# A change to a kernel

A Trainium2 kernel in raw Bass. Each change is traced through the code before it is run; then its result is given, and at the end why.

## The inputs

From the reference program:

~~~python
kernel_name = 'mk_xattn_ffn_d2_seqx_r4_1098a2'
~~~

The reference program's inputs, by name, type and shape:

~~~text
x: float32 [2, 1024, 256]
ctx_1024: float32 [2, 77, 256]
mask_Bx1x1xS2_ff0: float32 [2, 1, 1, 77]
mask_1x1xSxS2_ik0: int32 [1, 1, 1024, 77]
L0_xattn_cq_w: float32 [256, 256]
L0_xattn_cq_b: float32 [256]
L0_xattn_ck_w: float32 [256, 256]
L0_xattn_ck_b: float32 [256]
L0_xattn_cv_w: float32 [256, 256]
L0_xattn_cv_b: float32 [256]
L0_xattn_co_w: float32 [256, 256]
L0_xattn_co_b: float32 [256]
L0_xattn_co_g: float32 [256]
L0_xattn_co_be: float32 [256]
L0_xattn_sq_w: float32 [256, 256]
L0_xattn_sq_b: float32 [256]
L0_xattn_sk_w: float32 [256, 256]
L0_xattn_sk_b: float32 [256]
L0_xattn_sv_w: float32 [256, 256]
L0_xattn_sv_b: float32 [256]
L0_xattn_so_w: float32 [256, 256]
L0_xattn_so_b: float32 [256]
L0_xattn_so_g: float32 [256]
L0_xattn_so_be: float32 [256]
L0_xattn_fi_w: float32 [256, 1024]
L0_xattn_fi_b: float32 [1024]
L0_xattn_fo_w: float32 [1024, 256]
L0_xattn_fo_b: float32 [256]
L0_xattn_fo_g: float32 [256]
L0_xattn_fo_be: float32 [256]
L0_ffn_router_w: float32 [8, 256]
L0_ffn_w1: float32 [256, 2048]
L0_ffn_w2: float32 [2048, 256]
L1_xattn_Wq: float32 [256, 256]
L1_xattn_bq: float32 [256]
L1_xattn_Wk: float32 [256, 256]
L1_xattn_bk: float32 [256]
L1_xattn_Wv: float32 [256, 256]
L1_xattn_bv: float32 [256]
L1_xattn_Wo: float32 [256, 256]
L1_xattn_bo: float32 [256]
L1_xattn_prefix_k: float32 [16, 10, 16]
L1_xattn_prefix_v: float32 [16, 10, 16]
L1_ffn_fast_b: float32 [16, 16]
L1_ffn_w_fc: float32 [1024, 256]
L1_ffn_w_proj: float32 [256, 1024]
L1_ffn_u: float32 [1024, 16]
L1_ffn_v: float32 [16, 256]
L1_ffn_gate: float32 []
~~~

## The kernel

This version passes the check below. Parts that the changes do not touch are left out, as marked.

~~~python
from contextlib import ExitStack
import numpy as np
import concourse.bass as bass
from concourse import mybir
F32 = mybir.dt.float32
F32R = mybir.dt.float32r
BF16 = mybir.dt.bfloat16
I32 = mybir.dt.int32
ALU = mybir.AluOpType
ACT = mybir.ActivationFunctionType
AX = mybir.AxisListType.X
B, S, D, H = 2, 1024, 256, 16
DH = D // H
KD = D // 128
SC = 77
NP = 10
SC1 = SC + NP
F = 1024
MF = F // 128
E, W = 8, 256
R = 16
T = B * S // 128
BT = 4
N = BT * 128
TB = S // 128
BLOCKS = TB // BT
QT_PER_HEAD = S // 128
KP = 96
NH = B * H
VW = DH + 1
EPS = 1e-5
# ... lines 32 to 40 stand in the diff
    "LN0": dict(tr=1, tok=1),
    "QP": dict(tr=KD),
# ... lines 43 to 148 left out
    order, before = parsed(ORDER_A)
# ... lines 150 to 155 left out
def schedule_c():
    order, before = parsed(ORDER_C)
# ... lines 158 to 186 left out
    before(("RK", 0), ("GT", 1))
# ... lines 188 to 194 stand in the diff
        self.base, total = {}, credit
        for part, n in self.per.items():
            self.base[part] = total
            total += n * self.TRIPS[part]
        self.total = total
class Tally:
    def __init__(self, part, i=0):
        self.part, self.i, self.n = part, i, {}
    def at(self, s, n):
        return self.i * s.per[self.part] + max(s.base[self.part] + n, s.credit)
    def value(self, s):
        return self.at(s, self.n.get(s, 0))
    def next(self, s, m=1):
        self.n[s] = self.n.get(s, 0) + m
        return self.value(s)
    def back(self, s, lag):
        return self.at(s, self.n.get(s, 0) - lag)
    def slot(self, s, ring):
        before = s.base[self.part] - s.credit
        if isinstance(self.i, int):
            before += self.i * s.per[self.part]
        else:
            assert s.per[self.part] % ring == 0
        return (before + self.n.get(s, 0)) % ring
# ... lines 219 to 223 left out
    def close(self, *signals):
        for s in signals:
            assert self.n.get(s, 0) == s.per[self.part], (self.part, s.sem, self.n.get(s, 0), s.per[self.part])
# ... lines 227 to 243 left out
        last = max(range(k * BT, (k + 1) * BT), key=lambda t: self.counts[name, t][s])
        return self.after(s, name, last)
def build(nc, A, out):
    ctx = ExitStack()
    with ctx:
        place = {}
        def sb(name, shape, dt=F32):
            t = ctx.enter_context(nc.sbuf_tensor(name, shape, dt))
            place[name] = nc.sbuf_base - int(np.prod(shape[1:])) * (2 if dt == BF16 else 4)
            return t
        def over(name, shape, dt, where, skip=0):
            return nc.alloc_sbuf_tensor_at(name, shape, dt, offset=place[where] + 4 * skip)
        def ps(name, shape, dt=F32):
            return ctx.enter_context(nc.psum_tensor(name, shape, dt))
        def sem(name):
            return ctx.enter_context(nc.semaphore(name))
        X = sb("X", [128, T, D])
# ... lines 261 to 273 stand in the diff
        fifo = sb("fifo", [128, 2 * 2048])
# ... lines 275 to 284 left out
        VSW = sb("VSW", [128, H, 32])
        KBW = sb("KBW", [128, CHUNK_HEADS * SC1])
# ... lines 287 to 290 left out
        rows = {n: rows_a[:, j, :] for j, n in enumerate(names_a)}
# ... lines 292 to 296 left out
        identb = sb("identb", [128, 128], BF16)
# ... lines 298 to 308 left out
        wfc = xT3[:, :, :, :].rearrange("p b k n -> p (b k n)").rearrange("p (m d) -> p m d", m=MF)
        wproj = xT2[:, :, :, :].rearrange("p b k n -> p (b k n)").rearrange("p (m d) -> p m d", m=KD)
        QT = sb("QT", [128, KD, N])
# ... lines 312 to 315 left out
        OSB = sb("OSB", [128, 512])
        CA = sb("CA", [128, D])
        CAT = sb("CAT", [128, KD, 128])
# ... lines 319 to 324 stand in the diff
        hidH = over("hidH", [128, MF, N], F32R, "shared", 8192)
        hidL = over("hidL", [128, MF, N], F32R, "fifo")
# ... lines 327 to 331 left out
        MW = sb("MW", [128, 8, D])
# ... lines 333 to 338 stand in the diff
        small = sb("small", [128, 512])
# ... lines 340 to 357 left out
        pr, pw, eq, hot1, hot2, at, tmp = (v.rearrange("p (t e) -> p t e", e=E)
# ... lines 359 to 366 left out
        nm = small[:, 304:320].rearrange("p (r q) -> p r q", r=2)
        nres = small[:, 320:328]
# ... lines 369 to 375 stand in the diff
        kT1 = xTb[:, :, B * SC:2 * B * SC]
# ... lines 377 to 388 left out
        TN = OSB[:, 256:512]
        SQB = [v[:, :, :].rearrange("p r d -> p (r d)") for v in (HB, TOKM)]
        SCR = ps("SCR", [128, 4, 512])
        TR = ps("TR", [128, 2, 512])
        OUT = ps("OUT", [128, 2, 512])
# ... lines 394 to 400 stand in the diff
        x1_dram = nc.dram_tensor("x1", [128, T, D], F32)
        d_ctx, d_kv, d_low, d_tern, d_const, d_x, d_aw, d_cw, d_mask, d_prefix, d_fifo, d_moe, d_m2, \
            d_pieces, d_late, d_zero = (sem(n) for n in (
# ... lines 404 to 407 left out
        order_a, order_c = schedule_a(), schedule_c()
# ... lines 409 to 414 left out
        sc_full = Signal(sem("scores_full"), 1, **count("sc"))
# ... lines 416 to 436 left out
        d_ys = [sem(f"expert_out_stored_{r}") for r in range(2)]
# ... lines 438 to 478 stand in the diff
            with nc.allow_non_contiguous_dma(reason="biases and small transposed loads"):
                sp.dma_start(ctxs, A["ctx_1024"].rearrange("b s d -> s b d")).then_inc(d_ctx, 16)
                for dst, n in ((ck, "L0_xattn_ck_w"), (cv, "L0_xattn_cv_w"), (wk, "L1_xattn_Wk"), (wv, "L1_xattn_Wv")):
                    sp.dma_start(dst, r4(A[n])).then_inc(d_kv, 16)
                for dst, n in ((cols["ck_b"], "L0_xattn_ck_b"), (cols["bk"], "L1_xattn_bk")):
                    sp.dma_start(dst[:, :], col(A[n])).then_inc(d_kv, 16)
# ... lines 485 to 504 left out
                def load_biases(row_names, col_names, done):
                    for n in row_names:
                        sp.dma_start(rows[n], row(A["L1_xattn_bo" if n == "bo" else "L0_xattn_" + n])).then_inc(done, 16)
# ... lines 508 to 511 left out
                for dst, n in ((so, "L0_xattn_so_w"), (wq, "L1_xattn_Wq"), (wo, "L1_xattn_Wo")):
                    sp.dma_start(dst[:, :, :], r4(A[n])).then_inc(d_cw, 16)
# ... lines 514 to 519 stand in the diff
                        sp.wait_ge(tok_ready.sem, tl.after(tok_ready, "PN", t))
                        sp.dma_start(x1_dram[:, b * TB + t, :], TOK[:, t % 2, :]).then_inc(d_x1[t % 2], 16)
                    def store_pieces(k):
                        for e in range(2 * KD):
# ... lines 524 to 581 stand in the diff
                    sp.dma_start(TOKS[:, k % BLOCKS * BT:(k % BLOCKS + 1) * BT, :],
# ... lines 583 to 620 left out
        def _(pe):
# ... lines 622 to 639 left out
            def transposes(dst, srcs, ident=identf, width=128):
                for n, s in enumerate(srcs):
                    m, p = s.shape[1], s.shape[0]
                    ins = nc.tensor.transpose(dst[0:m, n * width:n * width + p], s, ident[0:p, 0:p])
                return ins
# ... lines 645 to 720 left out
                    def values(t):
                        self.copied("T", t)
                        bank = tr_bank(tl)
                        for h in range(H):
                            g, c = h % 4, h // 4
                            place = h % 8 // 2 * 4 + h // 8 * 2 + h % 2
                            ins = nc.tensor.matmul(bank[32 * g:32 * g + 32, c * 128:(c + 1) * 128], VSW[0:KP, h, :],
                                                   PTS[0:KP, place, :], start=True, stop=True)
                        ins.then_inc(tr_full.sem, 1)
# ... lines 730 to 734 left out
                        pe.wait_ge(out_done.sem, tl.after(out_done, "OT", t))
# ... lines 736 to 748 left out
            for b in range(B):
# ... lines 750 to 760 left out
                def self_values(t):
                    at.copied("LT", t)
                    at.token_major(xTb, sv, t, range(KD))
# ... lines 764 to 865 stand in the diff
                        .then_inc(out_full.sem, 1)
# ... lines 867 to 967 left out
        def _(act):
# ... lines 969 to 1007 left out
                    act.wait_ge(sc_done.sem, tl.after(sc_done, "S", t))
# ... lines 1009 to 1016 left out
                def values(t):
                    bank = emptied(tl)
                    nc.scalar.activation(OSB[:, :], bank, ACT.Copy).then_inc(tr_done.sem, 1)
# ... lines 1020 to 1023 left out
            for b in range(B):
                tl = Tally("a", b)
                def self_qk(k):
                    act.wait_ge(d_pieces, b * (BLOCKS * 4 * 16) + (k * 4 * 16 + DC))
                    for e in range(2 * KD):
                        bank = emptied(tl)
# ... lines 1030 to 1053 stand in the diff
                nc.scalar.activation(XN[:, m, :], wfc[:, m, :], ACT.Abs, accum_out=wscale[:, 0, m:m + 1])
            for m in range(KD):
                ins = nc.scalar.activation(TOKS[:, m * BT:(m + 1) * BT, :],
# ... lines 1057 to 1069 stand in the diff
                for hf in range(2):
                    bank = emptied(tl)
                    nc.scalar.activation(projT[:, 4 * hf:4 * hf + 4, m * 128:(m + 1) * 128],
                                         bank.rearrange("p (c n) -> p c n", c=4), ACT.Copy).then_inc(tr_done.sem, 1)
# ... lines 1074 to 1100 left out
        def _(dve):
            steps = [0]
            def link(ins):
                steps[0] += 1
                ins.then_inc(s_dve, 1)
                dve.wait_ge(s_dve, steps[0])
            class Chain:
                def __init__(self, i, per):
                    self.i, self.per, self.n, self.at = i, per, 0, steps[0]
                def __call__(self, ins):
                    self.n += 1
                    ins.then_inc(s_dve, 1)
                    dve.wait_ge(s_dve, self.i * self.per + (self.at + self.n))
                def close(self, trips):
                    assert self.n == self.per, self.n
                    steps[0] += self.per * trips
# ... lines 1117 to 1179 left out
            def links(order, **per_step):
                return sum(per_step.get(s[0], 0) for s in order)
# ... lines 1182 to 1204 left out
            def pass_start(tl, small_keys, small_values):
                dve.wait_ge(tr_done.sem, tl.value(tr_done))
                nc.vector.tensor_copy(KBW[:, 0:small_keys.shape[1]], small_keys)
# ... lines 1208 to 1214 stand in the diff
                    dve.wait_ge(d_x1[t % 2], b * (TB // 2 * 16) + (t // 2 * 16 + DC))
                    if t >= 2:
                        left(tl, "LT", t - 2)
# ... lines 1218 to 1229 stand in the diff
                    bank = filled(tl)
# ... lines 1231 to 1233 left out
                tl.walk(order_a, groups, attention(tl, chain, SC) | {
                    "VW": lambda: pass_start(tl, KB0[:, b, :], VS0[0:KP, b, :, :]), "LS": lambda t: moments(tl, chain, X[:, b * TB + t, :]), "LN0": input_norm,
# ... lines 1236 to 1274 stand in the diff
            link(nc.vector.tensor_scalar(sc[:, MF:], sc[:, MF:], 1.0 / F, 1e-5, ALU.mult, ALU.max))
# ... lines 1276 to 1322 stand in the diff
                ins = nc.vector.tensor_scalar(diag[:, m, :], identf[:, :], wscale[:, 0, MF + m:MF + m + 1], None, ALU.mult)
            ins.then_inc(diag_ready, 1)
            tl = Tally("w")
            for k in range(KD):
                for hf in range(2):
                    bank = filled(tl)
# ... lines 1329 to 1335 stand in the diff
                chain = Chain(0, links(order_c, SO=1, SN=2, FO=1, FN=5, GT=17, RK=11, CB=3, S=1, OT=1, PJ=1, FC=MF, FP=1))
# ... lines 1337 to 1431 left out
                    normalised(tl, chain, ("PJ", t), X[:, t, :], TOK[:, t % 2, :]).then_inc(tok_ready.sem, 1)
# ... lines 1433 to 1448 left out
        def _(pool):
            steps = [0]
            def link(ins):
                steps[0] += 1
                ins.then_inc(s_pool, 1)
                pool.wait_ge(s_pool, steps[0])
            for s in (sc_full, sc_done, ln_stats, aux_full, aux_done, pc_ready, l_ready, st_full, st_done, pv_full, pv_done):
                pool.sem_inc(s.sem, s.credit)
            for s in (d_pieces, *d_x1, *d_out, *d_oh):
                pool.sem_inc(s, DC)
            nc.gpsimd.memset(identf[:, :], 0.0)
# ... lines 1460 to 1465 stand in the diff
            nc.gpsimd.memset(VS0[:, :, :, :], 0.0)
# ... lines 1467 to 1470 left out
            for vs in (VS0, VS1):
                nc.gpsimd.memset(vs[:, :, :, DH:VW], 1.0).then_inc(c_ready.sem, 1)
            link(nc.gpsimd.affine_select(out=blockmask[:, :], in_=blockmask[:, :], compare_op=ALU.is_ge, fill=0.0,
                                         base=0, pattern=[[-DH, 128 // DH]], channel_multiplier=1))
            link(nc.gpsimd.affine_select(out=blockmask[:, :], in_=blockmask[:, :], compare_op=ALU.is_ge, fill=0.0,
                                         base=DH - 1, pattern=[[DH, 128 // DH]], channel_multiplier=-1))
# ... lines 1477 to 1495 left out
                def close(self, trips):
                    assert self.n == self.per, self.n
                    steps[0] += self.per * trips
# ... lines 1499 to 1527 left out
            def head_values(n, j):
                nc.gpsimd.tensor_copy(VH[:, j % 2, :, 0:VW], VX[:, n, :, :]).then_inc(vh_ready.sem, 1)
            def split(tl, chain, r):
                pool.wait_ge(sq_done.sem, tl.next(sq_done, QT_PER_HEAD))
                v = nm[:, r, :]
                chain(nc.gpsimd.tensor_copy(ms[:, r, 0:8], v))
                chain(nc.gpsimd.tensor_tensor(nres, v, ms[:, r, 0:8], ALU.subtract))
                chain(nc.gpsimd.tensor_copy(ms[:, r, 8:16], nres))
                nc.gpsimd.tensor_tensor(ms[:, r, 16:24], nres, ms[:, r, 8:16], ALU.subtract).then_inc(m_split.sem, 1)
                pool.wait_ge(m_split.sem, tl.next(m_split))
            pool.wait_ge(out_done.sem, out_done.base["b0"])
            tl = Tally("b0")
            chain = Chain(0, 6)
            for j in range(2):
                head_values(j, j)
# ... lines 1543 to 1577 stand in the diff
            tl = Tally("c")
# ... lines 1579 to 1617 left out
    for name, value in inputs.items():
# ... lines 1619 to 1627 left out
~~~

## The check

Each version is built for the chip and then run in the instruction-level simulator with its race detector on. The run must end, and the outputs must be finite and agree with the reference within bounds. A version can fail by a data race, a semaphore race, a deadlock, NaN or inf, wrong values, a read of memory that it has not written, or a refusal by the build. The simulator fills memory that was never written with NaN and refuses most reads of bytes that still belong to an earlier tile. The race detector takes semaphore waits and drains, with what follows from them, as order. Queue order serves between TensorE's matmuls and transposes, except in the row-tile case below; on another engine it does not order a compute instruction's write after an earlier compute instruction's read, whatever the distance. It also counts as data races, when nothing orders them, two engines on one PSUM bank and 32-partition quadrant, reads included; two matmuls from different row tiles of one tiling mode into one bank and quadrant; and two Pool instructions in which different Q7 cores both read or both write the same 16 partitions, the cores being counted from each operand's start partition. A wait on an engine's compute instruction covers its earlier compute instructions. Most reads of SBUF or PSUM bytes last written under another tensor's name are refused, padding included.

## Change 1, to the kernel above

~~~diff
--- before.py
+++ after.py
@@ -32,9 +32,9 @@
 DC = 16
 CHUNK_HEADS = 4
 NCH = H // CHUNK_HEADS
-QROWS = 6 * DH
+QROWS = 3 * DH
 NS = 2 * TB + E - 1
-UNROLL = 4
+SLOTS = 4
 STEP = {
     "VW": dict(vsw=1),
     "LS": dict(ln=1),
@@ -188,7 +188,7 @@
     before(("RK", 1), ("QP", 0))
     return order
 class Signal:
-    TRIPS = {"setup": 1, "a": B, "b0": 1, "b": NH // UNROLL - 1, "blast": 1, "w": 1, "c": 1}
+    TRIPS = {"setup": 1, "a": B, "b0": 1, "b": 1, "w": 1, "c": 1}
     def __init__(self, sem, credit=0, **per):
         self.sem, self.credit = sem, credit
         self.per = {part: per.get(part, 0) for part in self.TRIPS}
@@ -261,13 +261,14 @@
         shared = sb("shared", [128, 3 * 4096])
         VX = shared[:, 0:NH * 8 * VW].rearrange("p (n k d) -> p n k d", n=NH, k=8)
         o = NH * 8 * VW
-        PC = shared[:, o:o + 3072].bitcast(BF16).rearrange("p (e c n) -> p e c n", e=4, c=3)
         PTB = shared[:, o:o + 2048].rearrange("p (r n) -> p r n", r=2)
+        PC = [over(f"pieces_{e}", [128, 2, N], F32R, "shared", o + 1024 * e) for e in range(2 * KD - 1)]
         o += 3072
+        QX, KX = ([over(f"{name}_{r}", [128, S], F32R, "shared", o + 1024 * (2 * r + c)) for r in range(2)]
+                  for c, name in enumerate(("head_q", "head_k")))
+        o += 4096
         KB0 = shared[:, o:o + B * CHUNK_HEADS * SC].rearrange("p (b n) -> p b n", b=B)
-        QX = [shared[:, o + 512 * j:o + 512 * (j + 1)].bitcast(BF16) for j in range(UNROLL)]
-        KX = [shared[:, o + 2048 + 512 * j:o + 2048 + 512 * (j + 1)].bitcast(BF16) for j in range(UNROLL)]
-        assert o + 4096 <= 3 * 4096
+        assert o + B * CHUNK_HEADS * SC <= 3 * 4096
         w1 = shared[:, 0:4096].rearrange("p (k n) -> p k n", k=KD)
         w2 = shared[:, 4096:8192].rearrange("p (m n) -> p m n", m=2)
         hid = shared[:, 8192:12288].rearrange("p (m n) -> p m n", m=MF)
@@ -319,6 +320,7 @@
         TOKS = PTS[:, :, :].rearrange("p h n -> p (h n)").rearrange("p (t d) -> p t d", d=D)
         RR = sb("RR", [128, 2, N])
         HM = sb("HM", [128, 4, N])
+        PC.append(over(f"pieces_{2 * KD - 1}", [128, 2, N], F32R, "HM", 2 * N))
         pscale = sb("pscale", [128, D])
         diag = RR[:, 0, 0:256].rearrange("p (m n) -> p m n", m=KD)
         ones = RR[:, 1, 0:128]
@@ -333,6 +335,7 @@
         AR = MW[:, 0:2, :]
         AT = MW[:, 2:4, :].rearrange("p r (k n) -> p r k n", k=KD)
         GB = MW[:, 4:8, :].rearrange("p (r j) d -> p r j d", r=2)
+        ones_rows = over("ones_rows", [24, 128], F32R, "MW")
         tri = over("tri", [128, 128], BF16, "mask0")
         VH = HM[:, 0, :].rearrange("p (r k d) -> p r k d", r=2, d=32)
         OH = HM[:, 1, 0:256].rearrange("p (r q d) -> p r q d", r=2, d=DH)
@@ -369,7 +372,7 @@
         wscale = small[:, 480:510].rearrange("p (j m) -> p j m", j=3)
         gate = small[0:R, 352:353]
         ms = small[:, 360:384].bitcast(BF16).rearrange("p (r n) -> p r n", r=2)
-        MT = sb("MT", [24, 128], BF16)
+        MT = over("MT", [24, 128], F32R, "QT")
         ctxs = XN[0:SC, 0:B, :]
         ctxT = xT2[:, 0, :, 0:B * SC]
         kT = xTb[:, :, 0:B * SC]
@@ -394,7 +397,7 @@
         SQ = [TR, SCR[:, 2:4, :]]
         AUX = OUT[:, 0, :]
         PV = OUT[:, 1, :]
-        scratch = nc.dram_tensor("pieces", [2, 3, NH * DH, S], BF16)
+        scratch = nc.dram_tensor("pieces", [2, 2, NH * DH, S], F32)
         o_dram = nc.dram_tensor("self_out", [128, TB, NH * DH], F32)
         xs_dram = [nc.dram_tensor(f"dispatched_{b}", [NS * 128, D], F32) for b in range(B)]
         ys_dram = [nc.dram_tensor(f"expert_out_{b}", [NS * 128, D], F32) for b in range(B)]
@@ -438,41 +441,43 @@
         d_g = [sem(f"expert_out_gathered_{r}") for r in range(2)]
         d_o = [sem(f"self_out_loaded_{k}") for k in range(T // BT)]
         d_x1, d_out, d_oh = ([sem(f"{n}_{r}") for r in range(2)] for n in ("x1_stored", "out_stored", "head_out_stored"))
-        sq_full = Signal(sem("max_scores_full"), b0=2 * QT_PER_HEAD, b=UNROLL * QT_PER_HEAD,
-                         blast=(UNROLL - 2) * QT_PER_HEAD)
+        sq_full = Signal(sem("max_scores_full"), b0=2 * QT_PER_HEAD, b=(NH - 2) * QT_PER_HEAD)
         sq_done = Signal(sem("maxima_ready"), **sq_full.per)
-        aux_full = Signal(sem("transposes_full"), 1, b0=1, b=2 * UNROLL, blast=2 * UNROLL - 1)
+        aux_full = Signal(sem("transposes_full"), 1, b0=1, b=2 * NH - 1)
         aux_done = Signal(sem("transposes_taken"), 1, **aux_full.per)
-        st_full = Signal(sem("t_scores_full"), 1, b=UNROLL * 16, blast=UNROLL * 16)
+        st_full = Signal(sem("t_scores_full"), 1, b=NH * 2 * QT_PER_HEAD)
         st_done = Signal(sem("t_probs_ready"), 1, **st_full.per)
-        pv_full = Signal(sem("head_out_full"), 1, b=UNROLL, blast=UNROLL)
+        pv_full = Signal(sem("head_out_full"), 1, b=NH)
         pv_done = Signal(sem("head_out_done"), 1, **pv_full.per)
-        vh_ready = Signal(sem("head_values_ready"), b0=2, b=UNROLL, blast=UNROLL - 2)
-        m_split = Signal(sem("maxima_split"), b0=2, b=UNROLL, blast=UNROLL - 2)
+        vh_ready = Signal(sem("head_values_ready"), b0=2, b=NH - 2)
+        m_split = Signal(sem("maxima_split"), b0=2, b=NH - 2)
         c_ready = Signal(sem("constants_ready"), setup=6)
         s_dve, s_pool = sem("vector_step"), sem("gpsimd_step")
         kb1_ready = sem("layer_1_keys_ready")
         sums_ready = sem("weight_sums_ready")
         diag_ready = sem("scale_diagonal_ready")
         wscale_ready = sem("weight_scales_ready")
-        signs_ready = Signal(sem("weight_signs_ready"), b=1 + KD, blast=1 + KD)
-        tern_ready = Signal(sem("ternary_ready"), b=1, blast=1)
+        tern_ready = Signal(sem("ternary_ready"), b=(1 + KD) * MF)
         mask1_ready = Signal(sem("mask1_ready"), setup=1)
         setup_done = Signal(sem("setup_done"), setup=1)
-        d_head = [sem(f"head_loaded_{j}") for j in range(UNROLL)]
+        d_head = [sem(f"head_loaded_{j}") for j in range(SLOTS)]
+        d_ones = sem("ones_rows_stored")
         def r4(ap):
             return ap.rearrange("(k p) n -> p k n", p=128)
         def col(ap):
             return ap.rearrange("(k p) -> p k", p=128)
         def row(ap, parts=128):
             return ap.rearrange("(o n) -> o n", o=1).to_broadcast([parts, ap.shape[0]])
-        def aux_value(tl, j, last, output):
-            n = 0
-            for jj in range(j + 1):
-                n += not (last and jj == UNROLL - 1)
-                if jj < j or output:
-                    n += jj >= 1
-            return Tally(tl.part, tl.i).next(aux_done, n)
+        taken = {("max", 0): aux_done.base["b0"] + 1}
+        for n in range(NH):
+            if n + 1 < NH:
+                taken["max", n + 1] = aux_done.base["b0"] + len(taken) + 1
+            if n >= 1:
+                taken["out", n - 1] = aux_done.base["b0"] + len(taken) + 1
+        taken["out", NH - 1] = aux_done.base["b0"] + len(taken) + 1
+        assert taken["out", NH - 1] == aux_done.total
+        def half(n):
+            return 64 * (n // 2 % 2)
         block = ctx.enter_context(nc.Block())
         @block.sync
         def _(sp):
@@ -514,6 +519,18 @@
                 for k in range(KD):
                     sp.dma_start(routerT[:, k, :], A["L0_ffn_router_w"][:, k * 128:(k + 1) * 128]
                                  .rearrange("e p -> p e")).then_inc(d_cw, 16)
+                for r in range(2):
+                    for g in range(0, 128, 64):
+                        for c in range(3):
+                            sp.dma_start(KX[r][g + QROWS + c:g + QROWS + c + 1, :].bitcast(F32).rearrange("p (q t) -> p q t", t=128),
+                                         ones_rows[c * 8:c * 8 + 8, :].bitcast(F32)).then_inc(d_ones, 16)
+                def load_head(n):
+                    src = scratch[:, :, n * DH:(n + 1) * DH, :]
+                    q, k, g = QX[n % 2][:, :].bitcast(F32), KX[n % 2][:, :].bitcast(F32), half(n)
+                    sp.dma_start(q[g:g + 2 * DH, :], src[0, 0].unsqueeze(0).to_broadcast([2, DH, S])).then_inc(d_head[n % SLOTS], 16)
+                    sp.dma_start(k[g:g + 2 * DH, :], src[1]).then_inc(d_head[n % SLOTS], 16)
+                    sp.dma_start(q[g + 2 * DH:g + 3 * DH, :], src[0, 1]).then_inc(d_head[n % SLOTS], 16)
+                    sp.dma_start(k[g + 2 * DH:g + 3 * DH, :], src[1, 0]).then_inc(d_head[n % SLOTS], 16)
                 for b in range(B):
                     tl = Tally("a", b)
                     def store_x1(t):
@@ -524,58 +541,45 @@
                             sp.wait_ge(pc_ready.sem, tl.next(pc_ready))
                             dst = scratch[e // 2, :, :, :].rearrange("c r s -> r c s")[
                                 bass.ds(b * D + (e % 2) * 128, 128), :, k * N:(k + 1) * N]
-                            sp.dma_start(dst, PC[:, e]).then_inc(d_pieces, 16)
+                            sp.dma_start(dst, PC[e][:, :, :].bitcast(F32)).then_inc(d_pieces, 16)
+                    if b > 0:
+                        sp.wait_ge(d_pieces, DC + 16 * 4 * BLOCKS)
+                        for n in range(SLOTS):
+                            load_head(n)
                     tl.walk(order_a, groups, {"PN": store_x1, "QK": store_pieces})
                 sp.wait_ge(d_pieces, DC + 16 * 4 * B * BLOCKS)
                 for r in range(2):
                     sp.wait_ge(d_x1[r], DC + 16 * T // 2)
-                def load_head(n, j):
-                    src = scratch[:, :, bass.ds(n * DH, DH), :]
-                    for c, r, m in ((0, 0, 3), (1, 3, 2), (2, 5, 1)):
-                        rows = slice(r * DH, (r + m) * DH)
-                        sp.dma_start(QX[j][rows, :], src[0, c].unsqueeze(0).to_broadcast([m, DH, S]))\
-                            .then_inc(d_head[j], 16)
-                        sp.dma_start(KX[j][rows, :], src[1, 0:m]).then_inc(d_head[j], 16)
-                def store_output(n, r, taken):
-                    sp.wait_ge(aux_done.sem, taken)
-                    sp.dma_start(o_dram[:, :, bass.ds(n * DH, DH)], OH[:, r, :, :]).then_inc(d_oh[r], 16)
-                def move_maxima(taken, j):
-                    sp.wait_ge(aux_done.sem, taken)
+                def store_output(n):
+                    sp.wait_ge(aux_done.sem, taken["out", n])
+                    sp.dma_start(o_dram[:, :, n * DH:(n + 1) * DH], OH[:, n % 2, :, :]).then_inc(d_oh[n % 2], 16)
+                def move_maxima(n):
+                    sp.wait_ge(aux_done.sem, taken["max", n])
                     for c in range(3):
-                        row = QX[j][QROWS + c:QROWS + c + 1, :].rearrange("p (q t) -> p q t", t=128)
-                        sp.dma_start(row, MT[c * 8:c * 8 + 8, :]).then_inc(d_m2, 16)
-                for j in range(3):
-                    load_head(j, j)
+                        r = half(n) + QROWS + c
+                        sp.dma_start(QX[n % 2][r:r + 1, :].bitcast(F32).rearrange("p (q t) -> p q t", t=128),
+                                     MT[c * 8:c * 8 + 8, :].bitcast(F32)).then_inc(d_m2, 16)
                 sp.wait_ge(out_done.sem, out_done.base["b0"])
                 sp.wait_ge(tr_done.sem, tr_done.base["b0"])
                 sp.dma_start(wfc, A["L1_ffn_w_fc"].rearrange("(m p) d -> p m d", p=128)).then_inc(d_tern, 16)
                 sp.dma_start(wproj, A["L1_ffn_w_proj"].rearrange("(m p) d -> p m d", p=128)).then_inc(d_tern, 16)
                 sp.dma_start(fi, r4(A["L0_xattn_fi_w"])).then_inc(d_fifo, 16)
                 sp.dma_start(fo, A["L0_xattn_fo_w"].rearrange("(m p) n -> p m n", p=128)).then_inc(d_fifo, 16)
-                move_maxima(aux_done.base["b"], 0)
-                def head(tl, i, j, last):
-                    n = i * UNROLL + j
-                    if not (last and j >= 1):
-                        sp.wait_ge(pv_full.sem, tl.value(pv_full))
-                        load_head(n + 3, (j + 3) % UNROLL)
-                    tl.next(pv_full)
-                    if not (last and j == UNROLL - 1):
-                        move_maxima(aux_value(tl, j, last, False), (j + 1) % UNROLL)
-                    if j == 0:
+                move_maxima(0)
+                for n in range(NH):
+                    if n >= 1 and n + 3 < NH:
+                        sp.wait_ge(pv_full.sem, pv_full.base["b"] + n)
+                        load_head(n + 3)
+                    if n + 1 < NH:
+                        move_maxima(n + 1)
+                    if n >= 1:
+                        store_output(n - 1)
+                    if n % 4 == 1:
+                        i = n // 4
                         lo, hi = i // B * 6, min(i // B * 6 + 6, NS)
                         zeros = HB[:, 0, :].unsqueeze(1).to_broadcast([128, hi - lo, D])
                         sp.dma_start(xs_dram[i % B].rearrange("(s p) d -> p s d", p=128)[:, lo:hi, :], zeros).then_inc(d_zero, 16)
-                    if j >= 1:
-                        store_output(n - 1, (j - 1) % 2, aux_value(tl, j, last, True))
-                    if j == UNROLL - 1:
-                        store_output(n, j % 2, Tally(tl.part, tl.i).next(aux_done, aux_done.per[tl.part]))
-                for i in range(NH // UNROLL - 1):
-                    tl = Tally("b", i)
-                    for j in range(UNROLL):
-                        head(tl, i, j, False)
-                tl = Tally("blast")
-                for j in range(UNROLL):
-                    head(tl, NH // UNROLL - 1, j, True)
+                store_output(NH - 1)
                 for r in range(2):
                     sp.wait_ge(d_oh[r], DC + 16 * NH // 2)
                 def load_outputs(k):
@@ -764,102 +768,83 @@
                 tl.walk(order_a, groups, at.attention({0: ("VW",)}, SC, co) | {
                     "LN0": lambda t: at.transposed(XN[:, t, :], ("LN0", t)),
                     "QP": queries, "QK": self_qk, "SV": self_values})
-            def max_scores(tl, j, kt):
-                pair = SQ[tl.slot(sq_full, 2)]
-                tl.next(sq_full)
-                pe.wait_ge(sq_done.sem, tl.back(sq_full, 2))
-                for hf in range(2):
-                    ins = nc.tensor.matmul(pair[:, hf, :], QX[j][0:QROWS, kt * 128:(kt + 1) * 128],
-                                           KX[j][0:QROWS, hf * 512:(hf + 1) * 512], start=True, stop=True)
-                ins.then_inc(sq_full.sem, 1)
-            def aux_bank(tl):
-                pe.wait_ge(aux_done.sem, tl.value(aux_full))
-                tl.next(aux_full)
-                return AUX
-            def maxima_transpose(tl, r, heads):
-                pe.wait_ge(m_split.sem, heads)
-                bank = aux_bank(tl)
-                nc.tensor.transpose(bank.bitcast(BF16)[0:24, 0:128], ms[:, r, :], identb[:, :])\
+            def max_scores(tl, n, kt, hf):
+                if hf == 0:
+                    tl.next(sq_full)
+                    pe.wait_ge(sq_done.sem, tl.back(sq_full, 2))
+                rows = slice(half(n), half(n) + QROWS)
+                ins = nc.tensor.matmul(SQ[kt % 2][:, hf, :], QX[n % 2][rows, kt * 128:(kt + 1) * 128],
+                                       KX[n % 2][rows, hf * 512:(hf + 1) * 512], start=True, stop=True)
+                if hf == 1:
+                    ins.then_inc(sq_full.sem, 1)
+            def t_scores(tl, n, kt, hf):
+                bank = tl.slot(st_full, 2)
+                tl.next(st_full)
+                pe.wait_ge(st_done.sem, tl.back(st_full, 2))
+                rows = slice(half(n), half(n) + QROWS + 3)
+                nc.tensor.matmul(SCR[:, bank, :], KX[n % 2][rows, kt * 128:(kt + 1) * 128],
+                                 QX[n % 2][rows, hf * 512:(hf + 1) * 512], start=True, stop=True)\
+                    .then_inc(st_full.sem, 1)
+            def values(tl, n, kt, ahead):
+                pe.wait_ge(st_done.sem, tl.back(st_full, ahead))
+                if kt == 0:
+                    pe.wait_ge(pv_done.sem, tl.value(pv_full))
+                    pe.wait_ge(vh_ready.sem, n + 1)
+                for g in range(4):
+                    ins = nc.tensor.matmul(PV[32 * g:32 * g + 32, 0:256], VH[:, n % 2, kt, :],
+                                           PTB[:, kt % 2, g * 256:(g + 1) * 256], start=(kt == 0),
+                                           stop=(kt == QT_PER_HEAD - 1))
+                if kt == QT_PER_HEAD - 1:
+                    ins.then_inc(pv_full.sem, 1)
+                    tl.next(pv_full)
+            def maxima_transpose(n):
+                pe.wait_ge(m_split.sem, n + 1)
+                pe.wait_ge(aux_done.sem, taken["max", n] - 1)
+                nc.tensor.transpose(AUX.bitcast(BF16)[0:24, 0:128], ms[:, n % 2, :], identb[:, :])\
                     .then_inc(aux_full.sem, 1)
-            def head_out_transposes(tl):
-                pe.wait_ge(pv_done.sem, tl.value(pv_full))
-                bank = aux_bank(tl)
-                transposes(bank, [OSB[:, s * 128:(s + 1) * 128] for s in range(2)]).then_inc(aux_full.sem, 1)
+            def head_out_transposes(n):
+                pe.wait_ge(pv_done.sem, pv_done.base["b"] + n + 1)
+                pe.wait_ge(aux_done.sem, taken["out", n] - 1)
+                transposes(AUX, [OSB[:, s * 128:(s + 1) * 128] for s in range(2)]).then_inc(aux_full.sem, 1)
             tl = Tally("b0")
             pe.wait_ge(tr_done.sem, tr_done.base["b0"])
             pe.wait_ge(out_done.sem, out_done.base["b0"])
             pe.wait_ge(sc_done.sem, sc_done.base["b0"])
-            for j in range(2):
-                pe.wait_ge(d_head[j], 16 * 6)
+            for n in range(2):
+                pe.wait_ge(d_head[n], 16 * 4)
                 for kt in range(QT_PER_HEAD):
-                    max_scores(tl, j, kt)
-            maxima_transpose(tl, 0, 1)
-            tl.close(sq_full, aux_full)
-            def head(tl, i, j, last, rest):
-                n = i * UNROLL + j
-                def t_scores(kt):
                     for hf in range(2):
-                        bank = tl.slot(st_full, 2)
-                        tl.next(st_full)
-                        pe.wait_ge(st_done.sem, tl.back(st_full, 2))
-                        nc.tensor.matmul(SCR[:, bank, :], KX[j][0:QROWS + 3, kt * 128:(kt + 1) * 128],
-                                         QX[j][0:QROWS + 3, hf * 512:(hf + 1) * 512], start=True, stop=True)\
-                            .then_inc(st_full.sem, 1)
-                def values(kt, ahead):
-                    pe.wait_ge(st_done.sem, tl.back(st_full, ahead))
-                    if kt == 0:
-                        pe.wait_ge(pv_done.sem, tl.value(pv_full))
-                        pe.wait_ge(vh_ready.sem, (n + 1))
-                    for g in range(4):
-                        ins = nc.tensor.matmul(PV[32 * g:32 * g + 32, 0:256], VH[:, j % 2, kt, :],
-                                               PTB[:, kt % 2, g * 256:(g + 1) * 256], start=(kt == 0),
-                                               stop=(kt == QT_PER_HEAD - 1))
-                    if kt == QT_PER_HEAD - 1:
-                        ins.then_inc(pv_full.sem, 1)
-                        tl.next(pv_full)
+                        max_scores(tl, n, kt, hf)
+            maxima_transpose(0)
+            tl.close(sq_full)
+            tl = Tally("b")
+            pe.wait_ge(d_ones, 16 * 12)
+            for n in range(NH):
+                pe.wait_ge(d_m2, (n + 1) * 48)
+                if n + 2 < NH:
+                    pe.wait_ge(d_head[(n + 2) % SLOTS], 16 * 4 * ((n + 2) // SLOTS + 1))
                 for kt in range(QT_PER_HEAD):
-                    if kt == 0:
-                        pe.wait_ge(d_m2, (n + 1) * 48)
-                    t_scores(kt)
+                    for hf in range(2):
+                        t_scores(tl, n, kt, hf)
+                        if n + 2 < NH:
+                            max_scores(tl, n + 2, kt, hf)
                     if kt > 0:
-                        values(kt - 1, 2)
-                    elif rest:
-                        rest(2)
-                    if kt == 2 and not (last and j == UNROLL - 1):
-                        maxima_transpose(tl, (j + 1) % 2, n + 2)
-                    if kt == 4 and j >= 1:
-                        head_out_transposes(tl)
-                    if not (last and j >= 2):
-                        if kt == 0:
-                            pe.wait_ge(d_head[(j + 2) % UNROLL], (i + (1 + (j + 2) // UNROLL)) * (16 * 6))
-                            max_scores(tl, (j + 2) % UNROLL, 0)
-                        if rest or kt > 1:
-                            if kt > 0:
-                                max_scores(tl, (j + 2) % UNROLL, kt)
-                        elif kt == 0:
-                            max_scores(tl, (j + 2) % UNROLL, 1)
-                if j < UNROLL - 1:
-                    return lambda ahead: values(QT_PER_HEAD - 1, ahead)
-                values(QT_PER_HEAD - 1, 0)
-                head_out_transposes(tl)
-            for i in range(NH // UNROLL - 1):
-                tl = Tally("b", i)
-                rest = None
-                for j in range(UNROLL):
-                    rest = head(tl, i, j, False, rest)
-                tl.close(sq_full, st_full, pv_full, aux_full)
-            tl = Tally("blast")
-            rest = None
-            for j in range(UNROLL):
-                rest = head(tl, NH // UNROLL - 1, j, True, rest)
-            tl.close(sq_full, st_full, pv_full, aux_full)
+                        values(tl, n, kt - 1, 2)
+                    elif n > 0:
+                        values(tl, n - 1, QT_PER_HEAD - 1, 2)
+                    if kt == 3 and n + 1 < NH:
+                        maxima_transpose(n + 1)
+                    if kt == 5 and n >= 1:
+                        head_out_transposes(n - 1)
+            values(tl, NH - 1, QT_PER_HEAD - 1, 0)
+            head_out_transposes(NH - 1)
+            tl.close(sq_full, st_full, pv_full)
             tl = Tally("w")
             pe.wait_ge(sq_done.sem, sq_done.total)
             pe.wait_ge(aux_done.sem, aux_done.total)
             pe.wait_ge(st_done.sem, st_done.total)
             pe.wait_ge(pv_done.sem, pv_done.total)
             pe.wait_ge(tern_ready.sem, tern_ready.total)
-            pe.wait_ge(signs_ready.sem, signs_ready.total)
             for k in range(KD):
                 for hf in range(2):
                     transposes(out_bank(tl), [wfc[:, 4 * hf + c, k * 128:(k + 1) * 128] for c in range(4)])\
@@ -1030,24 +1015,17 @@
                         bias = cols["sq_b" if e < KD else "sk_b"][:, e % KD:e % KD + 1]
                         act.wait_ge(pc_ready.sem, tl.back(pc_ready, 1))
                         tl.next(pc_ready)
-                        nc.scalar.activation(PC[:, e, 0, :], bank, ACT.Identity, bias=bias)
+                        nc.scalar.activation(PC[e][:, 0, :], bank, ACT.Identity, bias=bias)
                         nc.scalar.activation(RR[:, e % 2, :], bank, ACT.Identity, bias=bias).then_inc(tr_done.sem, 1)
                 tl.walk(order_a, groups, attention(tl, SC, cols["cq_b"], xTb) | {
                     "LN0": lambda t: copy_transposed(tl, xT2[:, t // BT], t), "QK": self_qk})
             def head_output(tl):
                 act.wait_ge(pv_full.sem, tl.next(pv_full))
                 nc.scalar.activation(OSB[:, 0:256], PV[:, 0:256], ACT.Copy).then_inc(pv_done.sem, 1)
-            def head(tl, j):
-                for kt in range(QT_PER_HEAD):
-                    for hf in range(2):
-                        bank = tl.slot(st_full, 2)
-                        act.wait_ge(st_full.sem, tl.next(st_full))
-                        nc.scalar.activation(PTB[:, kt % 2, hf * 512:(hf + 1) * 512], SCR[:, bank, :], ACT.Exp,
-                                             scale=DH ** -0.5).then_inc(st_done.sem, 1)
-                    if kt == 0 and j > 0:
-                        head_output(tl)
-                if j == UNROLL - 1:
-                    head_output(tl)
+            def maxima_rows(n):
+                act.wait_ge(aux_full.sem, taken["max", n])
+                act.wait_ge(d_m2, n * 48)
+                nc.scalar.activation(MT[:, :], AUX.bitcast(BF16)[0:24, 0:128], ACT.Copy).then_inc(aux_done.sem, 1)
             act.wait_ge(d_pieces, DC + 16 * 4 * B * BLOCKS)
             act.wait_ge(d_tern, 32)
             for m in range(MF):
@@ -1057,13 +1035,21 @@
                                            wproj[:, m, :].rearrange("p (t d) -> p t d", d=D), ACT.Abs,
                                            accum_out=wscale[:, 0, MF + m:MF + m + 1])
             ins.then_inc(sums_ready, 1)
-            for i in range(NH // UNROLL - 1):
-                tl = Tally("b", i)
-                for j in range(UNROLL):
-                    head(tl, j)
-            tl = Tally("blast")
-            for j in range(UNROLL):
-                head(tl, j)
+            maxima_rows(0)
+            tl = Tally("b")
+            for n in range(NH):
+                for kt in range(QT_PER_HEAD):
+                    for hf in range(2):
+                        bank = tl.slot(st_full, 2)
+                        act.wait_ge(st_full.sem, tl.next(st_full))
+                        nc.scalar.activation(PTB[:, kt % 2, hf * 512:(hf + 1) * 512], SCR[:, bank, :], ACT.Exp,
+                                             scale=DH ** -0.5).then_inc(st_done.sem, 1)
+                    if kt == 0 and n >= 1:
+                        head_output(tl)
+                    if kt == 3 and n + 1 < NH:
+                        maxima_rows(n + 1)
+            head_output(tl)
+            tl.close(st_full, pv_full)
             act.wait_ge(d_late, 16 * 9)
             tl = Tally("w")
             for m in range(KD):
@@ -1208,7 +1194,7 @@
                 nc.vector.tensor_copy(VSW[0:KP, :, 0:VW], small_values).then_inc(vsw_ready.sem, 1)
             for b in range(B):
                 tl = Tally("a", b)
-                chain = Chain(b, links(order_a, LS=1, S=1, OT=1, PJ=1, PN=2, QK=2 * 2 * KD))
+                chain = Chain(b, links(order_a, LS=1, S=1, OT=1, PJ=1, PN=2))
                 def input_norm(t):
                     normalised(tl, chain, ("LS", t), X[:, b * TB + t, :], XN[:, t, :]).then_inc(tok_ready.sem, 1)
                 def projected_norm(t):
@@ -1218,12 +1204,9 @@
                     normalised(tl, chain, ("PJ", t), HB[:, t % 2, :], TOK[:, t % 2, :], affine="co")\
                         .then_inc(tok_ready.sem, 1)
                 def pieces(k):
-                    rest = HM[:, 2, :]
                     for e in range(2 * KD):
                         dve.wait_ge(tr_done.sem, tl.next(tr_done))
-                        chain(nc.vector.tensor_tensor(rest, RR[:, e % 2, :], PC[:, e, 0, :], ALU.subtract))
-                        chain(nc.vector.tensor_copy(PC[:, e, 1, :], rest))
-                        nc.vector.tensor_tensor(PC[:, e, 2, :], rest, PC[:, e, 1, :], ALU.subtract)\
+                        nc.vector.tensor_tensor(PC[e][:, 1, :], RR[:, e % 2, :], PC[e][:, 0, :].bitcast(F32), ALU.subtract)\
                             .then_inc(pc_ready.sem, 1)
                         dve.wait_ge(pc_ready.sem, tl.next(pc_ready))
                 def self_values(t):
@@ -1236,39 +1219,28 @@
                     "PJ": lambda t: with_residual(tl, chain, t, HB[:, t % 2, :], XN[:, t, :], "RA"),
                     "PN": projected_norm, "QK": pieces, "SV": self_values})
             chain.close(B)
-            dve.wait_ge(sc_full.sem, sc_full.base["b0"])
-            for j in range(UNROLL):
-                nc.vector.memset(KX[j][QROWS:QROWS + 3, :], 1.0)
             link(nc.vector.memset(HB[:, 0, :], 0.0))
-            def max_scores(tl, r, kt):
-                pair = SQ[tl.slot(sq_full, 2)]
+            def max_scores(tl, n, kt):
                 dve.wait_ge(sq_full.sem, tl.next(sq_full))
-                nc.vector.tensor_reduce(nm[:, r, kt:kt + 1], pair.rearrange("p h n -> p (h n)"), AX, ALU.max, negate=True)\
-                    .then_inc(sq_done.sem, 1)
+                nc.vector.tensor_reduce(nm[:, n % 2, kt:kt + 1], SQ[kt % 2].rearrange("p h n -> p (h n)"), AX, ALU.max,
+                                        negate=True).then_inc(sq_done.sem, 1)
                 tl.next(sq_done)
-            def aux_filled(tl):
-                dve.wait_ge(aux_full.sem, tl.next(aux_full))
-                return AUX
-            def maxima_rows(tl, stored):
-                bank = aux_filled(tl)
-                dve.wait_ge(d_m2, stored)
-                nc.vector.tensor_copy(MT[:, :], bank.bitcast(BF16)[0:24, 0:128]).then_inc(aux_done.sem, 1)
-            def head_out(tl, chain, n, r):
-                bank = aux_filled(tl)[:, 0:256].rearrange("p (s g d) -> p g s d", s=2, g=4)
+            def head_out(n):
+                dve.wait_ge(aux_full.sem, taken["out", n])
+                bank = AUX[:, 0:256].rearrange("p (s g d) -> p g s d", s=2, g=4)
                 rs = rsum[:, 0:8].rearrange("p (g s) -> p g s", s=2)
-                chain(nc.vector.reciprocal(rs, bank[:, :, :, DH]))
-                dve.wait_ge(d_oh[r], (n // 2) * 16 + DC)
-                nc.vector.tensor_tensor(OH[:, r, :, :].rearrange("p (g s) d -> p g s d", s=2),
+                link(nc.vector.reciprocal(rs, bank[:, :, :, DH]))
+                dve.wait_ge(d_oh[n % 2], (n // 2) * 16 + DC)
+                nc.vector.tensor_tensor(OH[:, n % 2, :, :].rearrange("p (g s) d -> p g s d", s=2),
                                         bank[:, :, :, 0:DH],
                                         rs.unsqueeze(3).to_broadcast([128, 4, 2, DH]), ALU.mult)\
                     .then_inc(aux_done.sem, 1)
-                dve.wait_ge(aux_done.sem, tl.value(aux_full))
+                dve.wait_ge(aux_done.sem, taken["out", n])
             tl = Tally("b0")
-            for j in range(2):
+            for n in range(2):
                 for kt in range(QT_PER_HEAD):
-                    max_scores(tl, j, kt)
-            maxima_rows(tl, 0)
-            tl.close(sq_full, aux_full)
+                    max_scores(tl, n, kt)
+            tl.close(sq_full)
             dve.wait_ge(sums_ready, 1)
             sc = wscale[:, 0, :]
             link(nc.vector.tensor_scalar(sc[:, 0:MF], sc[:, 0:MF], 1.0 / D, 1e-5, ALU.mult, ALU.max))
@@ -1276,47 +1248,17 @@
             nc.vector.tensor_scalar(wscale[:, 1, :], sc, 0.5, None, ALU.mult)
             nc.vector.tensor_scalar(wscale[:, 2, :], sc, -0.5, None, ALU.mult).then_inc(wscale_ready, 1)
             dve.wait_ge(wscale_ready, 1)
-            def signs(tl, chain, i):
-                def below(w, m):
-                    chain(nc.vector.tensor_scalar(TN[:, 0:w.shape[-1]], w, wscale[:, 2, m], None, ALU.is_lt))
-                def sign(w, m):
-                    nc.vector.scalar_tensor_tensor(w, w, wscale[:, 1, m], TN[:, 0:w.shape[-1]], ALU.is_gt, ALU.subtract)\
-                        .then_inc(signs_ready.sem, 1)
-                    dve.wait_ge(signs_ready.sem, tl.next(signs_ready))
-                parts = [(wfc[:, i, :], bass.ds(i, 1))]
-                parts += [(wproj[:, m, bass.ds(i * 128, 128)], slice(MF + m, MF + m + 1)) for m in range(KD)]
-                return {at: [lambda f=f, p=p: f(*p)] for at, f, p in zip(
-                    ((0, 1), (0, 7), (2, 1), (2, 7), (3, 1), (3, 7)), (below, sign) * 3, [p for p in parts for _ in range(2)])}
-            def head(tl, chain, i, j, last, share):
-                n = i * UNROLL + j
-                if not (last and j >= 2):
-                    dve.wait_ge(m_split.sem, (n + 1))
+            tl = Tally("b")
+            for n in range(NH):
+                if n + 2 < NH:
+                    dve.wait_ge(m_split.sem, n + 1)
                 for kt in range(QT_PER_HEAD):
-                    if kt == 3 and not (last and j == UNROLL - 1):
-                        maxima_rows(tl, (n + 1) * 48)
-                    if kt == 5 and j >= 1:
-                        head_out(tl, chain, n - 1, (j - 1) % 2)
-                    if not (last and j >= 2):
-                        max_scores(tl, j % 2, kt)
-                    for op in share.get((j, kt), ()):
-                        op()
-                if j == UNROLL - 1:
-                    head_out(tl, chain, n, j % 2)
-            for i in range(NH // UNROLL - 1):
-                tl = Tally("b", i)
-                chain = Chain(i, UNROLL + 3)
-                share = signs(tl, chain, i)
-                for j in range(UNROLL):
-                    head(tl, chain, i, j, False, share)
-                tl.close(sq_full, sq_done, aux_full)
-            chain.close(NH // UNROLL - 1)
-            tl = Tally("blast")
-            chain = Chain(0, UNROLL + 3)
-            share = signs(tl, chain, NH // UNROLL - 1)
-            for j in range(UNROLL):
-                head(tl, chain, NH // UNROLL - 1, j, True, share)
-            tl.close(sq_full, sq_done, aux_full)
-            chain.close(1)
+                    if kt == 6 and n >= 1:
+                        head_out(n - 1)
+                    if n + 2 < NH:
+                        max_scores(tl, n + 2, kt)
+            head_out(NH - 1)
+            tl.close(sq_full, sq_done)
             dve.wait_ge(d_late, 16 * 9)
             nc.vector.memset(ones, 1.0)
             for m in range(KD):
@@ -1329,7 +1271,7 @@
                     dst = fcT[:, k, hf * 512:(hf + 1) * 512]
                     nc.vector.tensor_tensor(dst, dst, bank, ALU.add).then_inc(out_done.sem, 1)
             nc.vector.tensor_copy(pscale[:, :], filled(tl)[:, 0:D]).then_inc(out_done.sem, 1)
-            dve.wait_ge(d_zero, 16 * NH // UNROLL)
+            dve.wait_ge(d_zero, 16 * NH // 4)
             link(nc.vector.memset(padded[:, 0:56], 0.0))
             tl = Tally("c")
             if True:
@@ -1460,6 +1402,7 @@
             nc.gpsimd.memset(identb[:, :], 0.0)
             nc.gpsimd.memset(blockmask[:, :], 1.0)
             nc.gpsimd.memset(minus_half, -0.5)
+            nc.gpsimd.memset(ones_rows[:, :], 1.0)
             nc.gpsimd.memset(onesb[:, :], 1.0)
             nc.gpsimd.memset(mask0[:, :, :], 0.0)
             nc.gpsimd.memset(mask1[:, :, :], 0.0)
@@ -1543,35 +1486,32 @@
             for j in range(2):
                 split(tl, chain, j)
             chain.close(1)
-            def ternary(tl, i, part):
-                pool.wait_ge(signs_ready.sem, tl.next(signs_ready))
-                if part > 0:
-                    return
-                w, scale = wfc[:, i, :], wscale[:, 0, bass.ds(i, 1)].to_broadcast([128, D])
-                nc.gpsimd.tensor_tensor(w, w, scale, ALU.mult).then_inc(tern_ready.sem, 1)
-            def head(tl, chain, i, j, last):
-                n = i * UNROLL + j
-                if not (last and j >= 2):
-                    split(tl, chain, j % 2)
-                    pool.wait_ge(pv_full.sem, tl.next(pv_full))
-                    head_values(n + 2, j)
-                if j != 1:
-                    ternary(tl, i, (0, None, 1, 2)[j])
+            def ternary(chain, w, m, scaled):
+                below = TN[:, 0:w.shape[-1]]
+                chain(nc.gpsimd.tensor_scalar(below, w, wscale[:, 2, m:m + 1], None, ALU.is_lt))
+                chain(nc.gpsimd.tensor_scalar(w, w, wscale[:, 1, m:m + 1], None, ALU.is_gt))
+                ins = nc.gpsimd.tensor_tensor(w, w, below, ALU.subtract)
+                if scaled:
+                    chain(ins)
+                    ins = nc.gpsimd.tensor_tensor(w, w, wscale[:, 0, m:m + 1].to_broadcast([128, D]), ALU.mult)
+                ins.then_inc(tern_ready.sem, 1)
             pool.wait_ge(sc_full.sem, sc_full.base["b0"])
             link(nc.gpsimd.memset(tri[:, :], 1.0))
             link(nc.gpsimd.affine_select(out=tri[:, :], in_=tri[:, :], compare_op=ALU.is_gt, fill=0.0, base=0,
                                          pattern=[[1, 128]], channel_multiplier=-1))
             pool.wait_ge(wscale_ready, 1)
-            for i in range(NH // UNROLL - 1):
-                tl = Tally("b", i)
-                chain = Chain(i, 3 * UNROLL)
-                for j in range(UNROLL):
-                    head(tl, chain, i, j, False)
-            chain.close(NH // UNROLL - 1)
-            tl = Tally("blast")
-            chain = Chain(0, 3 * (UNROLL - 2))
-            for j in range(UNROLL):
-                head(tl, chain, NH // UNROLL - 1, j, True)
+            tl = Tally("b")
+            chain = Chain(0, 3 * (NH - 2) + MF * (3 + 2 * KD))
+            for n in range(NH):
+                i = n // 4
+                if n % 4 == 0:
+                    ternary(chain, wfc[:, i, :], i, True)
+                elif n % 4 >= 2:
+                    ternary(chain, wproj[:, n % 4 - 2, i * 128:(i + 1) * 128], MF + n % 4 - 2, False)
+                if n + 2 < NH:
+                    split(tl, chain, n % 2)
+                    pool.wait_ge(pv_full.sem, tl.next(pv_full))
+                    head_values(n + 2, n % 2)
             chain.close(1)
             pool.wait_ge(sq_done.sem, sq_done.total)
             pool.wait_ge(d_late, 16 * 9)
~~~

### Trace

1. Inventory, in diff order.
   - Constants: `QROWS` 96 to 48, `SLOTS = 4`, one trip for part `b`, no `blast`.
   - `shared`: `PC` becomes F32R tensors over it, the fourth over `HM`. `QX`/`KX` become two F32R tensors each, and `KB0` moves.
   - `ones_rows` is laid over `MW` and `MT` over `QT`. `scratch` becomes two F32 pieces.
   - Signals: `aux_*`, `st_*`, `pv_*`, `sq_*` are recounted, `signs_ready` goes, `d_ones` and the `taken` table arrive.
   - SP: ones-row stores, `load_head` by half, heads 0 to 3 loaded inside phase a, and an unrolled head loop.
   - PE: `max_scores`, `t_scores`, `values` and the AUX transposes are rewritten.
   - Act: `PC[e]` is written, and `maxima_rows` comes from DVE.
   - DVE: `pieces` is shortened. The sign work, `maxima_rows` and the `KX` memset leave.
   - Pool: `ones_rows` memset. `ternary` now does the compares through `TN`.

2. Space in `shared`, 12288 floats. VX takes 32*8*17 = 4352. `pieces_0..2` lie at 4352 to 7424, heads at 7424 to 11520, and KB0 takes 616, ending at 12136. The heads use skips of 1024*(2r+c), four disjoint kilofloat blocks. `PTB` covers 4352 to 6400, over the pieces. Act writes it only after `act.wait_ge(d_pieces, DC + 16 * 4 * B * BLOCKS)`, so all piece stores have landed. This fits.

3. Do the head slots collide? Head n takes tensor n%2 and half 64*(n//2%2): heads 0 to 3 give (0,0), (1,0), (0,64), (1,64), and head 4 returns to (0,0). `load_head(n + 3)` follows a wait for `pv_full.base["b"] + n` = 1+n, so heads up to n-1 have finished their values. At n=1 this frees head 0 for head 4. At n=28 it frees head 27 for head 31. Four DMAs of 16 match `16 * 4 * (...)`. Rows g to g+47 hold q hi,hi,lo against k hi,lo,hi, giving hi·hi, hi·lo and lo·hi. Rows 48 to 50 hold the maxima and ones. The early loads read only batch 0's pieces, after its full store count. Ordering closes.

4. Is AUX counted correctly? `aux_done` starts with credit 1. `taken`: max0=2, max1=3, max2=4, out0=5, max3=6, out1=7; the last, out31, is 65. The total is 1+1+63 = 65. PE issues max at kt 3 and out at kt 5, in the same order, each waiting for its value minus one. Act and DVE therefore alternate and never increment unordered. `MT` is rewritten only after `act.wait_ge(d_m2, n * 48)`, so the earlier move has read it. Its bytes were `QT`'s; PE's reads of those precede the transpose that Act waits on.

5. Do row tiles share a bank? `t_scores(n)` and `max_scores(n+2)` run in opposite halves, hence different row tiles. The former uses SCR banks 0 and 1, the latter TR or SCR banks 2 and 3. A half change on one bank, such as head 1 to head 2 in SCR, waits on `st_done` with lag 2. The max pairs wait on `sq_done` with lag 2. Evacuation lies between, so no bank conflict.

6. Who writes `ones_rows` before SP reads it? Pool memsets it early, and later `c_ready` increments would cover it. SP's waits in the left-out lines before this loop decide that order, and they cannot be read. The same holds for setup uses of `MW`, `HM` slots 2 and 3 and the head area. The verdict cannot rest there. PE does wait for `d_ones` at 16*12, and the loop issues 2*2*3 = 12 DMAs.

7. Pool's new `ternary`: is `TN` (OSB columns 256 to 511) safe from one call to the next? In a call the first compare writes `below` and is chained, the second compare on `w` is chained, and the subtract reads `below`. With `scaled` true the subtract is chained too. With it false the subtract only does `ins.then_inc(tern_ready.sem, 1)`, and Pool waits on nothing after it.
   - n=0: scaled; the subtract is waited for. The unwaited multiply does not read `TN`.
   - n=2: not scaled; the subtract reads `TN[:, 0:128]` with no wait. Then `if n + 2 < NH` gives 4 < 32, and `split` chains three Pool operations. A wait on a later Pool instruction covers the subtract, so n=3's write of `TN` is ordered.
   - n=3: also unscaled, and its own `split` covers it before n=4's write.
   - n=26, 27: the same, as 28 and 29 are below 32.
   - n=30: 30%4=2, so unscaled with i=7; its subtract reads `TN[:, 0:128]`. Here n+2 = 32 is not below 32, so there is no `split`, no `pv_full` wait and no `head_values`.
   - n=31: 31%4=3, so unscaled at once. Its first instruction, `nc.gpsimd.tensor_scalar(below, ...)`, writes the same 128 columns. Chain's wait comes after that issue, not before.

8. Does anything else order that pair? The last chained wait at n=30 is for the second compare, which precedes the subtract. Increments of `tern_ready` are awaited only by PE. Queue order on Pool does not order a write after an earlier read. The GPSIMD reference in the Trainium skill likewise says that completion does not hold back the next Pool instruction. The two accesses stay unordered: a read of `TN` by the subtract for `wproj` block 0 and a write of `TN` by the compare for block 1.

9. The chain's count itself agrees: 3*30 for splits plus 8*(3+4) = 56 for the ternary work, against three chained operations per scaled call and two per unscaled call. There is no hang from it. Operands sit in SBUF, legal for Pool. DVE's loop with `m_split` and `taken` shows no stuck wait.

10. Weighing: the slot, AUX and bank accounting closes. The F32R matmuls fed by DMAs through F32 views leave some chance of a builder refusal, which no printed line settles. The unordered write after read on `TN` between n=30 and n=31 is present on every schedule, since the guard drops the only intervening waits. The forecast is a data race reported near the end of the head loop on Pool.

Verdict before the run: it fails with a data race (chance of passing: 10 in 100).

### Result

The version was refused by the build.

~~~text
AssertionError: memset: ap has dtype dt.float32r, which MEMSET cannot write (the compiler back end fails NEFF generation with NCC_IXCG864, an ISA check); memset a float32 bitcast of the access pattern instead, ap.bitcast(dt.float32), which fills it with the constant's float32 bits (a float32r matmul truncates the low 12 mantissa bits of whatever the tile holds)
  line 1565, in kernel: build(nc, aps, out)
  line 1390, in build: @block.gpsimd
  line 1405, in _: nc.gpsimd.memset(ones_rows[:, :], 1.0)
~~~

## Trying a fix

The message refuses `nc.gpsimd.memset(ones_rows[:, :], 1.0)` at line 1405: its operand is `dt.float32r`, which MEMSET cannot write. Change 1 allocates `ones_rows` as F32R through `over` and adds that memset, so the added memset set the refusal off. A repair can fill the same bytes through a float32 view; 1.0 has zero low mantissa bits, and SP already stores these rows through `bitcast(F32)`. No other printed memset takes an F32R tensor. The build stopped before the race found in steps 7 and 8 could show. At n=30 the unscaled subtract reads `TN`, no `split` follows, and n=31 overwrites it. A wait on each call's `tern_ready` increment supplies that order and leaves the Chain count alone.

~~~diff
--- before.py
+++ after.py
@@ -1403,5 +1403,5 @@
             nc.gpsimd.memset(blockmask[:, :], 1.0)
             nc.gpsimd.memset(minus_half, -0.5)
-            nc.gpsimd.memset(ones_rows[:, :], 1.0)
+            nc.gpsimd.memset(ones_rows[:, :].bitcast(F32), 1.0)
             nc.gpsimd.memset(onesb[:, :], 1.0)
             nc.gpsimd.memset(mask0[:, :, :], 0.0)
@@ -1496,4 +1496,5 @@
                     ins = nc.gpsimd.tensor_tensor(w, w, wscale[:, 0, m:m + 1].to_broadcast([128, D]), ALU.mult)
                 ins.then_inc(tern_ready.sem, 1)
+                pool.wait_ge(tern_ready.sem, tl.next(tern_ready))
             pool.wait_ge(sc_full.sem, sc_full.base["b0"])
             link(nc.gpsimd.memset(tri[:, :], 1.0))
~~~

The float32 view removes the refused dtype and keeps the bytes under `ones_rows`. The 24 calls of `ternary` give waits for 1 to 24, each on an increment just issued, so the new wait cannot deadlock and the total still matches. Remaining risk lies in what the build had not reached: other F32R checks, and setup uses of `MW`, `HM` or the head area in left-out lines. A pass is somewhat likelier than not. Chance of passing: 66 in 100.

The patched version passed the check.

The run confirms that the float32 view ends the refusal and that the rest, the wait included, passes; it was not run on a chip. The patch cures the fault and keeps the whole change. No run tested the wait alone. It follows every `ternary` call, though step 7 finds only the pair n=30, n=31 unordered. Declaring `ones_rows` as `F32` would be another place to mend the dtype.

## Why change 1 failed

The rule that decides the case comes from the build's own message: a memset may not take a float32r access pattern, whatever constant it writes, and a float32 bitcast of the same bytes may. Before the change the rows of ones were filled by `nc.vector.memset(KX[j][QROWS:QROWS + 3, :], 1.0)`, with `KX` a BF16 view, so this fill did not touch that dtype. The assertion fires while `build` traces the Pool body, before any simulation starts.

On a chip. The build refuses this version, so no program exists and nothing reaches a chip.

The trace in hindsight. Step 6 missed the fault. It took up `ones_rows` but asked only who writes it and when; the dtype in `[24, 128], F32R, "MW"` was never set beside its memset. Step 9 then said "Operands sit in SBUF, legal for Pool", which checks memory and not dtype. The diff bitcasts these tensors in its DMAs and in DVE's read of a piece, as in `PC[e][:, 0, :].bitcast(F32)`. It leaves the engines' writes bare: Act's into `PC[e][:, 0, :]` and `MT[:, :]`, DVE's into `PC[e][:, 1, :]`, and the memset. The printed lines show the memset's float32r operand, but that MEMSET alone of these writes is refused comes from the message and from the pass of the patched version, which leaves the others bare. Step 10 placed the F32R risk in the matmuls, and its forecast of a data race as the reported result was wrong.

Step 4 says that Act and DVE "alternate", which is not so at the ends: in the `taken` table the first three values are Act's (max0, max1, max2) and the last three are DVE's (out29, out30, out31). Its conclusion does not need the alternation, since PE waits for each value minus one before the next transpose.

The second fault named in steps 7 and 8, the unordered reuse of `TN` between n=30 and n=31, was never simulated: the failing version did not get past the build, and the patched version already has the wait on `tern_ready` after each call. Those steps hold on the printed lines if Pool's `Chain`, whose call is left out, issues and then waits as DVE's does. No run shows that the race would have been reported.

To carry over. When a change gives a tensor the dtype float32r, check every instruction that writes it, constant fills included: the message says MEMSET needs a float32 bitcast.
